# A change to a kernel

A Trainium2 kernel in raw Bass. Each change is traced through the code before it is run; then its result is given, and at the end why.

## The inputs

From the reference program:

~~~python
kernel_name = 'mk_gnn_ffn_d1_gnn_r8_6712c6'
~~~

The reference program's inputs, by name, type and shape:

~~~text
x: float32 [12500, 256]
src: int32 [200000]
dst: int32 [200000]
edge_weight: float32 [200000]
L0_gnn_W: float32 [256, 256]
L0_gnn_b: float32 [256]
L0_ffn_W_gat: float32 [256, 16]
L0_ffn_att_src: float32 [4, 4]
L0_ffn_att_dst: float32 [4, 4]
L0_ffn_b_gat: float32 [16]
L0_ffn_ln_gamma: float32 [16]
L0_ffn_ln_beta: float32 [16]
L0_ffn_W1: float32 [4, 256, 512]
L0_ffn_b1: float32 [4, 512]
L0_ffn_W2: float32 [4, 512, 256]
L0_ffn_b2: float32 [4, 256]
L0_ffn_edge_index: int32 [2, 131072]
~~~

## The kernel

This version passes the check below. Parts that the changes do not touch are left out, as marked.

~~~python
from contextlib import ExitStack
import concourse.bass as bass
from concourse import mybir
F32 = mybir.dt.float32
BF16 = mybir.dt.bfloat16
I32 = mybir.dt.int32
ALU = mybir.AluOpType
ACT = mybir.ActivationFunctionType
AX_X = mybir.AxisListType.X
ds = bass.ds
P = 128
NODES = 12500
FEAT = 256
TILES = -(-NODES // P)
NPAD = TILES * P
FULL_TILES = NODES // P
LAST_ROWS = NODES - FULL_TILES * P
CH = 7
# ... lines 19 to 22 left out
GT = 4
GROUPS = -(-ETILES // GT)
EBLOCKS = -(-ETILES // P)
ECOLS = EBLOCKS * P
# ... lines 27 to 29 left out
HALVES = FEAT // P
GEDGES = 131072
GCOLS = GEDGES // P
KEY_SHIFT = 14
KEY_TOP = 1 << 28
HCOLS = 16
HPIECES = GCOLS // HCOLS
STRIP = 4
HEADS, EXPERTS = 4, 4
HID = 2 * FEAT
HE = HEADS * EXPERTS
FB = HID // P
PAIRS = TILES // 2
N2 = 2 * P
TERMS = [0, 88, TILES]
SPREAD_BEFORE = 22
BLOCK = 128
# ... lines 47 to 52 stand in the diff
SLOPE = 0.2
class Shared:
    pass
class Count:
    def __init__(self, eng, sem, start=0):
        self.eng, self.sem, self.n = eng, sem, start
    def inc(self, ins):
        self.n += 1
        return ins.then_inc(self.sem, 1)
    def done(self, ins):
        self.inc(ins)
        self.eng.wait_ge(self.sem, self.n)
def build(nc, x, src, dst, edge_weight, W, b, W_gat, att_src, att_dst, b_gat, gamma, beta,
# ... lines 66 to 70 left out
    m.x1_dram = dram("x1_dram", (NPAD, FEAT))
    m.y_dram = dram("y_dram", (NPAD, EXPERTS, FEAT))
# ... lines 73 to 76 left out
    with ExitStack() as top:
        def sem(name):
            return top.enter_context(nc.semaphore(name))
        def keep(name, shape, dt=F32):
            return top.enter_context(nc.sbuf_tensor(name, shape, dt))
        m.ident = keep("ident", [P, P])
# ... lines 83 to 85 left out
        m.src_sorted = keep("src_sorted", [P, GCOLS], I32)
        m.seg_keep = keep("seg_keep", [P, GCOLS])
        m.dst_first = keep("dst_first", [P, 1], I32)
        m.first_end = keep("first_end", [P, 1], I32)
        m.link = keep("link", [P, 2])
        m.first_pos = keep("first_pos", [P, TILES], I32)
        m.last_pos = keep("last_pos", [P, TILES], I32)
        m.has_edges = keep("has_edges", [P, TILES])
        m.node_row = keep("node_row", [P, TILES, ROWF])
        m.node_dst = keep("node_dst", [P, TILES, HEADS])
# ... lines 96 to 107 stand in the diff
            m.dst_t = sb("dst_t", [P, ECOLS])
            m.src_t = sb("src_t", [P, ECOLS], I32)
            m.ew_t = sb("ew_t", [P, ECOLS])
            m.step_group = sb("step_group", [P, STEPS], I32)
            m.step_tile = sb("step_tile", [P, STEPS], I32)
            m.step_code = sb("step_code", [P, STEPS], I32)
            m.step_base = sb("step_base", [P, STEPS])
            m.group_end = sb("group_end", [P, GROUPS], I32)
            m.rows = sb("rows", [P, RING, GT, FEAT])
            m.g_stats = sb("g_stats", [P, RING, GT, 6])
            m.g_mv = sb("g_mv", [P, RING, GT, 2])
            m.g_shift = sb("g_shift", [P, RING, GT])
            m.s_got = [sem(f"rows_gathered{k}") for k in range(RING)]
            m.s_gst, m.s_gvar, m.s_gstd = sem("a_group_stats"), sem("a_group_var"), sem("a_group_std")
            m.s_grcp, m.s_gscale, m.s_gn = sem("a_group_reciprocal"), sem("a_group_scale"), sem("a_group_normed")
# ... lines 123 to 128 stand in the diff
    for j in range(GT):
        q = v.bn_stats(m.g_stats[:, g, j, :], m.rows[:, g, j, :])
    q.then_inc(m.s_gst, 1)
    v.wait_ge(m.s_gst, g + 1)
    for j in range(GT):
# ... lines 134 to 144 left out
def group_normalise(act, m, g):
    act.wait_ge(m.s_gscale, g + 1)
    for j in range(GT):
        q = act.activation(m.rows[:, g, j, :], m.rows[:, g, j, :], ACT.Identity,
                           scale=m.g_mv[:, g, j, 1:2], bias=m.g_shift[:, g, j:j + 1])
    q.then_inc(m.s_gn, 1)
def layernorm_and_plan(nc, sem, x, src, dst, ew, feats, m):
    with ExitStack() as ctx:
        def sb(name, shape, dt):
# ... lines 154 to 171 stand in the diff
        gi, gf, ge = part[:, 0:GROUPS].bitcast(I32), part[:, GROUPS:2 * GROUPS], part[:, 2 * GROUPS:3 * GROUPS]
        last = part[:, 3 * GROUPS:3 * GROUPS + STEPS].bitcast(I32)
        giota = m.seg_keep[:, 0:STEPS]
        odd = m.seg_keep[:, STEPS:2 * STEPS].bitcast(I32)
        gend = sb("gend", [P, 4], F32)
        passed = spent[:, 0:4 * STEPS].rearrange("p (q s) -> p q s", q=4)
        gdiag = spent[:, 4 * STEPS:4 * STEPS + 4 * P].rearrange("p (q n) -> p q n", q=4)
        stepf = spent[:, 4 * STEPS + 4 * P:6 * STEPS + 4 * P].rearrange("p (q s) -> p q s", q=2)
        turn = ctx.enter_context(nc.psum_tensor("turn", [P, 2, 2048], F32))
# ... lines 181 to 183 left out
        s_xin, s_out = m.s_load, m.s_store
        s_scale = sem("a_scale")
        s_clear = sem("a_x_cleared")
        s_var, s_std, s_norm = sem("a_var"), sem("a_std"), sem("a_norm")
        s_rcp = sem("a_reciprocal")
        s_v, s_t, s_ev = sem("a_statistics"), sem("a_turned"), sem("a_turn_read")
# ... lines 190 to 197 left out
        def tile_of(n, t):
            return xlast[:] if n == END and t == CH - 1 else xin[n % XB][:, t, :]
        def edges(eng, a, t, s):
            eng.dma_start(t[:, 0:EBLOCKS - 1, :], a[0:main].rearrange("(b q e) -> q b e", q=P, e=P)).then_inc(s, 16)
            eng.dma_start(t[0:rest, EBLOCKS - 1, :],
                          a[main:main + rest * P].rearrange("(q e) -> q e", e=P)).then_inc(s, 16)
# ... lines 204 to 210 stand in the diff
            def load(n):
                k = n % XB
                if n == END:
                    sp.dma_start(xin[k][:, 0:CH - 1, :], x_tiles[:, n * CH:FULL_TILES, :]).then_inc(s_xin[k], 16)
                    sp.wait_ge(s_clear, 1)
                    sp.dma_start(xlast[0:LAST_ROWS, :], x[FULL_TILES * P:NODES, :]).then_inc(s_xin[k], 16)
                else:
                    sp.dma_start(xin[k], x_tiles[:, n * CH:(n + 1) * CH, :]).then_inc(s_xin[k], 16)
            def store(n):
                k = n % XB
                sp.wait_ge(s_norm, n + 1)
                if n == END:
                    sp.dma_start(f_tiles[:, n * CH:TILES - 1, :], xin[k][:, 0:CH - 1, :]).then_inc(s_out[k], 16)
                    sp.dma_start(f_tiles[:, TILES - 1, :], xlast[:]).then_inc(s_out[k], 16)
                else:
                    sp.dma_start(f_tiles[:, n * CH:(n + 1) * CH, :], xin[k]).then_inc(s_out[k], 16)
            sp.wait_ge(s_raw0, 1)
            edges(sp, src, raw_i[:, 1], s_raw[0])
            for n in range(XB):
                load(n)
            for n in range(CHUNKS):
                store(n)
                if 1 <= n <= CHUNKS - XB:
                    sp.wait_ge(s_out[n - 1], 16)
                    load(n - 1 + XB)
            for k in range(XB):
                sp.wait_ge(s_out[k], m.stores[k])
        @block.gpsimd
        def _(pool):
# ... lines 240 to 247 left out
            pool.memset(xlast[:], 0.0).then_inc(s_clear, 1)
# ... lines 249 to 255 left out
            pool.affine_select(out=last_sel[:], in_=last_sel[:], compare_op=ALU.not_equal, fill=1.0,
                               base=1 - P, pattern=[[0, P]], channel_multiplier=1).then_inc(s_const, 1)
            pool.wait_ge(s_ev, 1)
            for g in range(RING):
                if g == RING - 4:
                    pool.wait_ge(s_ev, 2)
                for j in range(GT):
                    pool.indirect_dma_start(m.rows[:, g, j, :], None, x,
                                            bass.IndirectOffsetOnAxis(ap=m.src_t[:, g * GT + j:g * GT + j + 1], axis=0)
                                            ).then_inc(m.s_got[g], 16)
        @block.scalar
        def _(act):
            act.wait_ge(s_raw0, 3)
            edges(act, dst, raw_i[:, 0], s_raw[1])
            edges(act, ew, raw_f[:, 2], s_raw[2])
            def deviation(n):
                k = n % XB
                act.wait_ge(s_var, n + 1)
                act.activation(rstd[:, k, :], mv[:, k, :, 1], ACT.Sqrt, bias=m.eps[:, 0:1]).then_inc(s_std, 1)
            def normalise(n):
                k = n % XB
                act.wait_ge(s_scale, n + 1)
                for t in range(CH):
                    q = act.activation(tile_of(n, t), tile_of(n, t), ACT.Identity,
                                       scale=rstd[:, k, t:t + 1], bias=shift[:, k, t:t + 1])
                q.then_inc(s_norm, 1)
            act.wait_ge(s_const, 1)
            deviation(0)
            for n in range(CHUNKS):
                if n + 1 < CHUNKS:
                    deviation(n + 1)
                g = n - (CHUNKS - PRE_DONE)
                if g >= 0:
                    group_deviation(act, m, g)
                normalise(n)
                if g >= 0:
                    group_normalise(act, m, g)
        @block.vector
        def _(v):
            c = Count(v, s_edge)
            def statistics(n):
                k = n % XB
                v.wait_ge(s_xin[k], (n // XB) * 16 + (32 if n == END else 16))
                for t in range(CH):
                    q = v.bn_stats(stats[:, k, t, :], tile_of(n, t))
                q.then_inc(s_v, 1)
                v.wait_ge(s_v, n + 1)
# ... lines 303 to 305 left out
            def scale(n):
# ... lines 307 to 312 left out
            def turned(n, t):
                v.wait_ge(s_t, n + 1)
                c.done(v.tensor_copy(t[:], turn[:, n % 2, 0:ECOLS]))
                v.sem_inc(s_ev, 1)
            def plan_groups():
# ... lines 318 to 336 left out
                v.sem_inc(s_ev, 1)
# ... lines 338 to 381 left out
        def _(pe):
            pe.wait_ge(s_const, 5)
            for n, a in enumerate((1, 0, 2)):
                if n < 2:
                    pe.wait_ge(s_edge, (1, 3)[n])
                else:
                    pe.wait_ge(s_raw[2], 3 * 16)
                    pe.wait_ge(s_ev, 1)
                for q in range(EBLOCKS):
                    t = pe.transpose(turn[:, n % 2, q * P:(q + 1) * P], raw_f[:, a, q, :], m.ident[:])
                t.then_inc(s_t, 1)
            pe.wait_ge(s_ev, 2)
            pe.matmul(turn[:, 1, 0:GROUPS], last_sel[:], m.dst_t[:, GT - 1:GROUPS * GT:GT],
                      start=True, stop=True).then_inc(s_t, 1)
            pe.wait_ge(s_ev, 4)
            for q in range(4):
                w = min(P, GROUPS - q * P)
                t = pe.matmul(turn[:, 0, 0:STEPS], m.ones[0:w, :], passed[0:w, q, :], start=(q == 0), stop=(q == 3))
            t.then_inc(s_t, 1)
# ... lines 401 to 404 left out
def weighted_sums(nc, sem, feats, edge_index, x, W, b, W_gat, att_src, att_dst, W1, b1, W2, b2, m):
    XS = 4
    with ExitStack() as ctx:
        def sb(name, shape, dt=F32):
# ... lines 409 to 448 stand in the diff
        psTS, psX, psH, psC = pb("sums_and_xc_turned"), pb("x1_product"), pb("h_product"), pb("counts")
        psS, psY = psTS[:, 0:FEAT], psTS[:, FEAT:2 * FEAT]
# ... lines 451 to 453 left out
        s_got = m.s_got
        s_past = sem("b_past")
        s_rel, s_hot, s_mm = sem("b_rel"), sem("b_hot_ready"), sem("b_step_multiplied")
# ... lines 457 to 468 left out
        block = ctx.enter_context(nc.Block())
# ... lines 470 to 493 left out
        def _(sp):
            sp.dma_start(key_i[0], edge_index[1, :].rearrange("(p j) -> p j", p=P)).then_inc(s_ei, 16)
            sp.dma_start(key_i[1], edge_index[0, :].rearrange("(p j) -> p j", p=P)).then_inc(s_ei, 16)
            sp.dma_start(w_raw[:], W.rearrange("(o p) i -> p o i", p=P)).then_inc(s_w, 16)
# ... lines 498 to 508 left out
            for e in range(EXPERTS):
                sp.dma_start(m.b2r[:, e, :], b2[e:e + 1, :].to_broadcast([P, FEAT])).then_inc(s_experts, 16)
            with nc.allow_non_contiguous_dma(reason="a bias of 8 KB, once"):
                for e in range(EXPERTS):
                    sp.dma_start(m.b1c[:, e, :], b1[e, :].rearrange("(k p) -> p k", p=P)).then_inc(s_experts, 16)
            sp.wait_ge(s_pc, PC)
            flat = m.adst_first.rearrange("(q p n) c -> q p (n c)", q=8, p=P)
            for q in range(8):
                sp.dma_start(flat[q], zeros[:]).then_inc(s_zo, 16)
            for g in range(RING):
                sp.wait_ge(m.s_gn, g + 1)
                sp.sem_inc(s_ready, 1)
            with sp.Fori(1, full_rounds) as i:
                for k in range(RING):
                    sp.wait_ge(s_got[k], i * (16 * GT) + 16 * GT)
                    sp.sem_inc(s_ready, 1)
            for k in range(left):
                sp.wait_ge(s_got[k], (full_rounds + 1) * 16 * GT)
                sp.sem_inc(s_ready, 1)
            sp.wait_ge(s_experts, 16 * (HALVES + FB + 2 * EXPERTS))
# ... lines 529 to 536 left out
        def _(pool):
            def gather(g):
                for j in range(GT):
                    pool.indirect_dma_start(rows[:, g % RING, j, :], None, feats,
                                            bass.IndirectOffsetOnAxis(ap=m.src_t[:, g * GT + j:g * GT + j + 1], axis=0)
                                            ).then_inc(s_got[g % RING], 16)
            def refill(g):
                end = pool.value_load(m.group_end[0:1, g - RING:g - RING + 1], min_val=1, max_val=STEPS)
                pool.wait_ge(s_mm, end)
                pool.sem_inc(s_past, 1)
                gather(g)
# ... lines 548 to 559 left out
            c.inc(pool.affine_select(out=shift_dn[:], in_=shift_dn[:], compare_op=ALU.not_equal, fill=1.0,
                                     base=1, pattern=[[-1, P]], channel_multiplier=1))
# ... lines 562 to 572 left out
        def _(act):
            def load(d, slot):
                if isinstance(d, int) and d == TILES - 1:
                    act.dma_start(xs[0:LAST_ROWS, slot, :], x[FULL_TILES * P:NODES, :]).then_inc(s_xin, 16)
                else:
                    act.dma_start(xs[:, slot, :], x[0:FULL_TILES * P, :].rearrange("(t p) f -> t p f", p=P)[
                        ds(d, 1), :, :].rearrange("t p f -> p (t f)")).then_inc(s_xin, 16)
            def tile(j, r):
# ... lines 581 to 587 left out
                if not real or 2 <= j < TILES + 2:
                    n = j - 2
                    if not real or n >= 2:
                        act.wait_ge(s_x1o[par], j * 8 - (16 + 8 * par))
                        act.sem_inc(s_past, 1)
# ... lines 593 to 595 left out
                    act.sem_inc(s_past, 1)
                    act.mul(m.mean[:, ds(n, 1)], m.mean[:, ds(n, 1)], -1.0 / FEAT).then_inc(s_a, 1)
                    act.dma_start(m.x1_dram.rearrange("(t p) f -> t p f", p=P)[ds(n, 1), :, :].rearrange(
                        "t p f -> p (t f)"), x1[:, par, :]).then_inc(s_x1o[par], 16)
                    act.wait_ge(s_a, j * 2 - 2)
                    act.sem_inc(s_past, 1)
# ... lines 602 to 613 left out
            act.sem_inc(s_evac, 1)
# ... lines 615 to 619 left out
            act.copy(w_t[:], psX[:, :].rearrange("p (k o) -> p k o", k=HALVES)).then_inc(s_wte, 1)
# ... lines 621 to 630 left out
            def deviation(q):
                a, b = TERMS[q], TERMS[q + 1]
                act.activation(std[:, a:b], m.rstd[:, a:b], ACT.Sqrt, bias=m.eps[:, 0:1], scale=1.0 / FEAT
                               ).then_inc(s_std, 1)
# ... lines 635 to 644 left out
        def _(pe):
# ... lines 646 to 674 left out
            def step(s, r):
# ... lines 676 to 681 left out
                t.then_inc(s_mm, 1)
# ... lines 683 to 687 left out
            def count(q):
# ... lines 689 to 724 left out
        def _(v):
            c = Count(v, s_s)
            def one_hots(s, r, first=False):
                g = v.value_load(m.step_group[0:1, ds(s, 1)], min_val=0, max_val=GROUPS - 1)
                if not first:
                    v.wait_ge(s_mm, s - (XS - 1))
# ... lines 731 to 783 left out
            def sort_piece(n, buf):
# ... lines 785 to 795 left out
                if 9 <= n < PIECES - 1:
                    v.sem_inc(s_turn, 1)
                return buf
            def sort_end(buf):
# ... lines 800 to 814 left out
                v.sem_inc(s_turn, 1)
# ... lines 816 to 827 left out
            def hots(q):
# ... lines 829 to 836 left out
                v.sem_inc(s_hh, 1)
            def positions():
                v.wait_ge(s_hm, HPIECES + 1)
                c.done(v.tensor_copy(cnt[:], psC[:, 0:TILES]))
                v.sem_inc(s_cnt, 1)
# ... lines 842 to 851 left out
                v.sem_inc(s_pos, 1)
            def terms(q):
# ... lines 854 to 862 left out
                for k, o in enumerate((m.node_row[:, a:b, HE:ROWF], m.node_dst[:, a:b, :])):
# ... lines 864 to 867 left out
                    v.sem_inc(s_row, 1)
# ... lines 869 to 876 left out
            for n in range(UNITS):
                with v.Fori(CUT[n], CUT[n + 1]) as u:
                    for r in range(XS):
                        one_hots(u * XS + r, r)
# ... lines 881 to 886 left out
                    buf = sort_piece(n, buf)
                if n == PIECES - 1:
                    sort_end(buf)
# ... lines 890 to 895 stand in the diff
            return ctx.enter_context(nc.sbuf_tensor(name, shape, dt))
        NBUF = 3
        w1, w2, b1c, b2r = m.w1, m.w2, m.b1c, m.b2r
        xd = sb("d_x", [P, 2, 2, FEAT])
        yn = sb("d_y", [P, 2, FEAT])
        yt = sb("d_yt", [P, 2, HALVES, N2])
        hid = sb("hid", [P, 2, FB, N2])
        yo = sb("yo", [P, EXPERTS, 2, FEAT])
        got = sb("got", [P, NBUF, BLOCK, STATE])
# ... lines 905 to 923 left out
        psO = [ctx.enter_context(nc.psum_tensor(f"d_expert{n}", [P, 2, FEAT], F32)) for n in range(2)]
        psY = ctx.enter_context(nc.psum_tensor("d_y_turned", [P, HALVES, N2], F32))
        psE = ctx.enter_context(nc.psum_tensor("e_turn", [P, 512], F32))
# ... lines 927 to 929 left out
        s_l1, s_hid, s_l2, s_yo = sem("d_l1"), sem("d_hidden_ready"), sem("d_l2"), sem("d_out_ready")
        s_st = [sem(f"d_stored{e}") for e in range(EXPERTS)]
        s_got = [sem(f"d_gathered{k}") for k in range(NBUF)]
# ... lines 933 to 938 stand in the diff
        by_expert = lambda a: a.rearrange("p (h x) -> p h x", x=EXPERTS)
        head = [ch // EXPERTS if ch < HE else ch - HE for ch in range(ROWF)]
        state_rows = m.state_dram.rearrange("(p j) c -> p j c", p=P)
        special = {SPREAD_PAIR} | set(BLOCK_PAIR) | {i + 1 for i in BLOCK_PAIR}
        def pairs_in_order(eng, pair):
            i = 1
            while i < PAIRS:
                n = i
                while n + 1 < PAIRS - 2 and n not in special and n + 1 not in special:
# ... lines 948 to 953 left out
                else:
                    for k in range(2):
                        pair(i + k, (i + k) % 2)
                    i += 2
        block = ctx.enter_context(nc.Block())
        @block.sync
        def _(sp):
            sp.wait_ge(m.s_sc, 16 * TILES)
            sp.dma_start(adst[:], m.adst_first.rearrange("(p j) h -> p j h", p=P)).then_inc(s_ad, 16)
            for b in range(BLOCKS):
# ... lines 964 to 973 stand in the diff
                k = b % NBUF
                if b >= NBUF:
                    pool.wait_ge(s_kept[k], b // NBUF * 16)
                for j in range(BLOCK):
                    pool.indirect_dma_start(got[:, k, j, 0:ROWF], None, m.row_dram,
# ... lines 979 to 984 stand in the diff
                                    bass.IndirectOffsetOnAxis(ap=m.first_end[:], axis=0)).then_inc(s_row, 16)
            pool.wait_ge(s_merged, 1)
            pool.indirect_dma_start(m.state_dram, bass.IndirectOffsetOnAxis(ap=m.first_end[:], axis=0),
                                    row[:], None).then_inc(s_put, 16)
            pool.wait_ge(s_put, 16)
        @block.scalar
        def _(act):
            def load(i, k):
                act.dma_start(xd[:, k, :, :], m.x1_dram.rearrange("(t p) f -> p t f", p=P)[:, ds(i * 2, 2), :]
                              ).then_inc(s_x[k], 16)
# ... lines 995 to 1003 left out
            def store(n, e, i):
                act.wait_ge(s_yo, n + 1)
                act.dma_start(m.y_dram.rearrange("(t p) e f -> p t e f", p=P)[:, ds(i * 2, 2), e, :], yo[:, e, :, :]
                              ).then_inc(s_st[e], 16)
            def exponentials(b):
# ... lines 1009 to 1011 left out
                act.activation(by_head(rows[:, :, HE:ROWF]), logit[:], ACT.Exp).then_inc(s_a, 1)
                act.copy(by_head(rows[:, :, ROWF:STATE]), mx[:, :, 1:BLOCK + 1]).then_inc(s_a, 1)
            def pair(i, k, first=False):
                fixed = isinstance(i, int)
                for e in range(EXPERTS):
                    hidden(i * EXPERTS + e, e, first=first and e < 2)
                    if e == 0 and not (fixed and i >= PAIRS - 2):
                        load(i + 2, k)
                    if e >= 1:
                        store(i * EXPERTS + (e - 1), e - 1, i)
                    elif not first:
                        store(i * EXPERTS - 1, EXPERTS - 1, i - 1)
                if fixed and i in BLOCK_PAIR:
                    exponentials(BLOCK_PAIR.index(i))
# ... lines 1026 to 1036 left out
            for e in range(EXPERTS):
                act.wait_ge(s_st[e], 16 * PAIRS)
        @block.tensor
        def _(pe):
# ... lines 1041 to 1069 left out
            def pair(i, k, first=False):
                for e in range(EXPERTS):
                    if e == 2 and not (isinstance(i, int) and i == PAIRS - 1):
                        turn(i + 1)
                    layer1(i, k, i * EXPERTS + e, e, first=first and e < 2)
                    if e >= 1:
                        layer2(i * EXPERTS + (e - 1), e - 1, first=first and e < 3)
                    elif not first:
                        layer2(i * EXPERTS - 1, EXPERTS - 1)
            def turn_tail(n, w):
# ... lines 1080 to 1084 left out
                pe.transpose(psB[:, 0:w], carried[0:w, 0:P], m.ident[0:w, 0:w]).then_inc(s_t, 1)
# ... lines 1086 to 1096 left out
        def _(v):
            c = Count(v, s_v)
            def outs(n, e, i, first=False):
                v.wait_ge(s_l2, n + 1)
                if not first:
                    v.wait_ge(s_st[e], i * 16)
                v.tensor_tensor(yo[:, e, :, :], psO[e % 2][:], b2r[:, e:e + 1, :].to_broadcast([P, 2, FEAT]),
                                ALU.add).then_inc(s_yo, 1)
            def normalise(i, k):
                v.wait_ge(s_x[k], (i // 2) * 16 + 16 if isinstance(i, int) else i * 8 + (16 - 8 * k))
# ... lines 1107 to 1112 left out
            def out_of_psum(i, k):
                v.wait_ge(s_ty, i + 1)
                v.tensor_copy(yt[:, k, :, :], psY[:]).then_inc(s_yt, 1)
# ... lines 1116 to 1125 left out
            def maxima(b):
                rows = got[:, b % NBUF, :, :]
                j = slice(b * BLOCK, (b + 1) * BLOCK)
                v.wait_ge(s_got[b % NBUF], 16 * BLOCK * (b // NBUF + 1))
# ... lines 1130 to 1138 left out
                v.sem_inc(s_go, 1)
            def messages(b):
                rows = got[:, b % NBUF, :, :]
                keep = m.seg_keep[:, b * BLOCK:(b + 1) * BLOCK]
# ... lines 1143 to 1149 left out
            def sums(b, start, stop):
# ... lines 1151 to 1154 left out
            def block_end(b):
                c.done(v.tensor_copy(last[:], got[:, b % NBUF, BLOCK - 1, 0:ROWF]))
                v.sem_inc(s_fin, 1)
# ... lines 1158 to 1173 left out
            def pair(i, k, first=False):
                fixed = isinstance(i, int)
                more = not (fixed and i == PAIRS - 1)
                if more:
                    normalise(i + 1, 1 - k)
                for e in range(EXPERTS):
                    outs(i * EXPERTS + e, e, i, first=first)
                    if e == 1 and more:
                        out_of_psum(i + 1, 1 - k)
                    if fixed:
                        slot(i, e)
            def carry(n, w, start, op0, op1):
                v.sem_inc(s_ask, 1)
# ... lines 1187 to 1191 left out
                v.sem_inc(s_ask, 1)
# ... lines 1193 to 1219 left out
            v.sem_inc(s_go, 1)
# ... lines 1221 to 1231 left out
            v.sem_inc(s_go, 1)
# ... lines 1233 to 1236 left out
            c.inc(v.tensor_copy(row[:, ROWF:STATE], row_max[:]))
            c.done(v.tensor_tensor(row[:, 0:ROWF], row[:, 0:ROWF], cin[:, 1, :], ALU.add))
            v.sem_inc(s_merged, 1)
def combine(nc, sem, b_gat, gamma, beta, out, m):
    with ExitStack() as ctx:
# ... lines 1242 to 1253 stand in the diff
        e0 = sb("e0", [P, T, HEADS])
        w1 = sb("f_w1", [P, T, HEADS])
        w0 = e0
        num = sb("num", [P, T, HE])
        tmp = sb("f_tmp", [P, T, HE])
        vec = sb("vec", [P, 3, HE])
# ... lines 1260 to 1318 stand in the diff
                                            bass.IndirectOffsetOnAxis(ap=m.last_pos[:, t:t + 1], axis=0),
                                            bounds_check=GEDGES - 1, oob_is_err=False).then_inc(s_got[part], 16)
        @block.scalar
        def _(act):
            def weights(n):
                a, b = PART[n], PART[n + 1]
                act.wait_ge(s_go, 3 * n + 1)
                act.activation(w1[:, a:b, :], w1[:, a:b, :], ACT.Exp).then_inc(s_a, 1)
                act.activation(w0[:, a:b, :], w0[:, a:b, :], ACT.Exp).then_inc(s_a, 1)
            def deviation(n):
                a, b = PART[n], PART[n + 1]
                act.wait_ge(s_go, 3 * n + 2)
                act.activation(one[:, 1, a:b], one[:, 1, a:b], ACT.Sqrt, bias=m.eps[:, 0:1]).then_inc(s_a, 1)
            def gate(n):
# ... lines 1333 to 1342 stand in the diff
            wide = lambda a: a.rearrange("p t (h x) -> p t h x", x=EXPERTS)
            c.done(v.tensor_tensor(e0[:], m.node_row[:, :, HE:ROWF], m.node_dst[:], ALU.add))
            c.done(v.scalar_tensor_tensor(e0[:], e0[:], SLOPE, e0[:], ALU.mult, ALU.max))
            c.done(v.tensor_scalar(one[:, 0, :], m.has_edges[:], BIG, -BIG, ALU.mult, ALU.add))
            def gates(part):
                a, b = PART[part], PART[part + 1]
                n4 = [P, b - a, HEADS]
                heads4 = lambda q: q[:, :, :, None].to_broadcast(n4 + [EXPERTS])
                per16 = lambda q: q[:, :, None].to_broadcast([P, b - a, HE])
                row = lambda n: vec[:, n:n + 1, :].to_broadcast([P, b - a, HE])
                has4 = m.has_edges[:, a:b, None].to_broadcast(n4)
                v.wait_ge(s_got[part], 16 * (b - a))
# ... lines 1355 to 1359 left out
                v.sem_inc(s_go, 1)
                v.wait_ge(s_a, 4 * part + 2)
# ... lines 1362 to 1370 left out
                v.wait_ge(s_c, 48)
# ... lines 1372 to 1378 left out
                v.sem_inc(s_go, 1)
                v.wait_ge(s_a, 4 * part + 3)
# ... lines 1381 to 1396 left out
                c.done(v.tensor_reduce(one[:, 3, a:b], sc[:, a:b, :], AX_X, ALU.max))
                c.done(v.tensor_tensor(ge[:, a:b, :], sc[:, a:b, :], one[:, 3, a:b][:, :, None].to_broadcast([P, b - a, EXPERTS]), ALU.subtract))
                v.sem_inc(s_go, 1)
                v.wait_ge(s_a, 4 * part + 4)
                c.done(v.tensor_tensor(ge[:, a:b, :], ge[:, a:b, :], rank[:, a:b, :], ALU.mult))
# ... lines 1402 to 1431 stand in the diff
def kernel(**inputs):
    import numpy as _np
    import concourse.bacc as _bacc
# ... lines 1435 to 1446 left out
~~~

## The check

Each version is built for the chip and then run in the instruction-level simulator with its race detector on. The run must end, and the outputs must be finite and agree with the reference within bounds. A version can fail by a data race, a semaphore race, a deadlock, NaN or inf, wrong values, a read of memory that it has not written, or a refusal by the build. The simulator fills memory that was never written with NaN and refuses most reads of bytes that still belong to an earlier tile. The race detector takes semaphore waits and drains, with what follows from them, as order. Queue order serves between TensorE's matmuls and transposes, except in the row-tile case below; on another engine it does not order a compute instruction's write after an earlier compute instruction's read, whatever the distance. It also counts as data races, when nothing orders them, two engines on one PSUM bank and 32-partition quadrant, reads included; two matmuls from different row tiles of one tiling mode into one bank and quadrant; and two Pool instructions in which different Q7 cores both read or both write the same 16 partitions, the cores being counted from each operand's start partition. A wait on an engine's compute instruction covers its earlier compute instructions. Most reads of SBUF or PSUM bytes last written under another tensor's name are refused, padding included.

## Change 1, to the kernel above

~~~diff
--- before.py
+++ after.py
@@ -47,6 +47,8 @@
 BLOCKS = GCOLS // BLOCK
 SPREAD_PAIR = 7
 BLOCK_PAIR = [11, 15, 21, 27, 33, 39, 45]
+SLOTS = 14
+AHEAD = 4
 ROWF = HE + HEADS
 STATE = HE + 2 * HEADS
 BIG = 1.5e38
@@ -96,12 +98,20 @@
         m.mean = keep("mean", [P, TILES])
         m.rstd = keep("rstd_all", [P, TILES])
         m.shift = keep("shift", [P, TILES])
-        m.w1 = keep("w1", [P, HALVES, EXPERTS, HID])
-        m.w2 = keep("w2", [P, FB, EXPERTS, FEAT])
-        m.b1c = keep("b1c", [P, EXPERTS, FB])
-        m.b2r = keep("b2r", [P, EXPERTS, FEAT])
-        m.s_load = [sem(f"tile_loaded{k}") for k in range(10)]
-        m.s_store = [sem(f"tile_stored{k}") for k in range(10)]
+        m.s_load = [sem(f"tile_loaded{k}") for k in range(SLOTS)]
+        m.s_store = [sem(f"tile_stored{k}") for k in range(SLOTS)]
+        layers = top.enter_context(ExitStack())
+        def weights(name, shape):
+            return layers.enter_context(nc.sbuf_tensor(name, shape, F32))
+        m.plan = keep("edge_plan", [P, 3 * ECOLS])
+        m.ns = m.plan[:, 0:TILES * STATE].rearrange("p (t c) -> p t c", c=STATE)
+        m.ys_ahead = keep("ys_ahead", [P, AHEAD, 2, EXPERTS, FEAT])
+        m.xs_ahead = m.plan[:, TILES * STATE:TILES * STATE + AHEAD * 2 * FEAT].rearrange(
+            "p (k t f) -> p k t f", t=2, f=FEAT)
+        m.w1 = weights("w1", [P, HALVES, EXPERTS, HID])
+        m.w2 = weights("w2", [P, FB, EXPERTS, FEAT])
+        m.b1c = weights("b1c", [P, EXPERTS, FB])
+        m.b2r = weights("b2r", [P, EXPERTS, FEAT])
         with ExitStack() as part1:
             def sb(name, shape, dt=F32):
                 return part1.enter_context(nc.sbuf_tensor(name, shape, dt))
@@ -123,6 +133,7 @@
             layernorm_and_plan(nc, sem, x, src, dst, edge_weight, feats, m)
             weighted_sums(nc, sem, feats, edge_index, x, W, b, W_gat, att_src, att_dst, W1, b1, W2, b2, m)
         attention_and_experts(nc, sem, m)
+        layers.close()
         combine(nc, sem, b_gat, gamma, beta, out, m)
 def group_statistics(v, m, g):
     v.wait_ge(m.s_got[g], 16 * GT)
@@ -154,18 +165,19 @@
             return ctx.enter_context(nc.sbuf_tensor(name, shape, dt))
         XB = 8
         LENT = 2
-        own = sb("xin", [P, XB - 2 * LENT, CH, FEAT], F32)
+        own = [m.ys_ahead[:, q].rearrange("p t e f -> p (t e f)")[:, 0:CH * FEAT].rearrange("p (t f) -> p t f", f=FEAT)
+               for q in range(XB - 2 * LENT)]
         xlast = sb("x_last", [P, FEAT], F32)
         lent_w = [a[:].rearrange("p a b c -> p (a b c)")[:, q * CH * FEAT:(q + 1) * CH * FEAT].rearrange(
             "p (t f) -> p t f", f=FEAT) for a in (m.w1, m.w2) for q in range(LENT)]
-        xin = lent_w + [own[:, q, :, :] for q in range(XB - 2 * LENT)]
+        xin = lent_w + own
         stats = sb("stats", [P, XB, CH, 6], F32)
         mv = sb("mv", [P, XB, CH, 2], F32)
         rstd = sb("rstd", [P, XB, CH], F32)
         shift = sb("a_shift", [P, XB, CH], F32)
         raw_i = m.rows[:].rearrange("p r t f -> p (r t f)")[:, (RING - 4) * GT * FEAT:(RING - 4) * GT * FEAT + 2 * ECOLS
                                                             ].bitcast(I32).rearrange("p (a b e) -> p a b e", a=2, e=P)
-        spent = sb("raw", [P, 3 * ECOLS], F32)
+        spent = m.plan
         raw_f = spent[:].rearrange("p (a b e) -> p a b e", a=3, e=P)
         last_sel = sb("last_sel", [P, P], F32)
         part = m.node_row[:].rearrange("p t c -> p (t c)")
@@ -204,7 +216,7 @@
             eng.dma_start(t[rest:rest + 1, EBLOCKS - 1, 0:tail],
                           a[main + rest * P:EDGES].rearrange("(q e) -> q e", q=1)).then_inc(s, 16)
         m.loads = m.stores = [16 * (len(range(k, CHUNKS, XB)) + (k == END % XB)) if k < XB else 0
-                              for k in range(10)]
+                              for k in range(SLOTS)]
         block = ctx.enter_context(nc.Block())
         @block.sync
         def _(sp):
@@ -409,40 +421,47 @@
             return ctx.enter_context(nc.sbuf_tensor(name, shape, dt))
         def pb(name, cols=512):
             return ctx.enter_context(nc.psum_tensor(name, [P, cols], F32))
+        plan_used = [0]
+        def lent(n):
+            a = plan_used[0]
+            plan_used[0] = a + n
+            return m.plan[:, a:a + n]
         rows = m.rows
         rel = sb("rel", [P, XS, GT])
-        hot = sb("hot", [P, XS, GT, P])
-        key = [m.seg_keep[:], m.src_sorted[:].bitcast(F32), sb("key", [P, GCOLS])[:]]
+        hot = m.ys_ahead[:, 0].rearrange("p t e f -> p (t e f)").rearrange("p (r j n) -> p r j n", j=GT, n=P)
+        key = [m.seg_keep[:], m.src_sorted[:].bitcast(F32), lent(GCOLS)]
         key_i = [m.seg_keep[:].bitcast(I32), m.src_sorted[:], key[2].bitcast(I32)]
         sign = sb("sign", [P, 2])
         shift_dn = sb("shift_dn", [P, P])
         lastd = sb("lastd", [P, 2])
         first = sb("first", [P, 2], I32)
-        w_raw = sb("w_raw", [P, HALVES, FEAT])
-        w_t = sb("w_t", [P, HALVES, FEAT])
+        w_raw = lent(HALVES * FEAT).rearrange("p (h f) -> p h f", f=FEAT)
+        w_t = lent(HALVES * FEAT).rearrange("p (h f) -> p h f", f=FEAT)
         wg = sb("wg", [P, HALVES, HE])
         brow = sb("brow", [1, FEAT])
         zero_b = sb("b_zeros", [1, FEAT], BF16)
-        sums = sb("sums", [P, FEAT])
-        sums_t = sb("sums_t", [P, FEAT])
-        xs = sb("x_ring", [P, XS, FEAT])
-        x1 = sb("x1", [P, 2, FEAT])
-        xc = sb("xc", [P, FEAT])
-        xc_t = sb("xc_t", [P, FEAT])
-        squares = sb("squares", [P, FEAT])
-        lo = sb("lo", [P, GCOLS], BF16)
-        hi = sb("hi", [P, GCOLS], BF16)
-        hot_lo = sb("hot_lo", [P, 2, HCOLS, P], BF16)
-        hot_hi = sb("hot_hi", [P, 2, HCOLS, TILES], BF16)
-        di = hot_lo[:].rearrange("p n a b -> p (n a b)").bitcast(I32)[:, 0:GCOLS]
+        sums = lent(FEAT)
+        sums_t = lent(FEAT)
+        xs = m.ys_ahead[:, 3].rearrange("p t e f -> p (t e f)")[:, 0:XS * FEAT].rearrange("p (r f) -> p r f", f=FEAT)
+        x1 = lent(2 * FEAT).rearrange("p (h f) -> p h f", f=FEAT)
+        xc = lent(FEAT)
+        xc_t = lent(FEAT)
+        squares = lent(FEAT)
+        lo, hi = (m.ys_ahead[:, 3].rearrange("p t e f -> p (t e f)")[:, XS * FEAT:XS * FEAT + GCOLS].bitcast(BF16)
+                  [:, n * GCOLS:(n + 1) * GCOLS] for n in range(2))
+        hot_lo = m.ys_ahead[:, 1].rearrange("p t e f -> p (t e f)").bitcast(BF16)[:, 0:2 * HCOLS * P].rearrange(
+            "p (n a b) -> p n a b", n=2, b=P)
+        hot_hi = m.ys_ahead[:, 2].rearrange("p t e f -> p (t e f)").bitcast(BF16)[:, 0:2 * HCOLS * TILES].rearrange(
+            "p (n a b) -> p n a b", n=2, b=TILES)
+        di = hot_lo.rearrange("p n a b -> p (n a b)").bitcast(I32)[:, 0:GCOLS]
         iota_b = sb("iota_b", [P, P], BF16)
         before = sb("before", [P, P])
-        cnt = sb("cnt", [P, TILES])
-        tot = sb("tot", [P, TILES])
-        pos = sb("pos", [P, 2, TILES])
+        cnt = lent(TILES)
+        tot = lent(TILES)
+        pos = lent(2 * TILES).rearrange("p (n t) -> p n t", n=2)
         att = sb("att", [P, 2, HE])
-        prod = hot_lo[:].rearrange("p n a b -> p (n a b)").bitcast(F32)[:, 0:TILES * HE].rearrange("p (t c) -> p t c", c=HE)
-        zeros = sb("zeros", [P, 512])
+        prod = hot_lo.rearrange("p n a b -> p (n a b)").bitcast(F32)[:, 0:TILES * HE].rearrange("p (t c) -> p t c", c=HE)
+        zeros = lent(512)
         std = sb("std_all", [P, TILES])
         psA = pb("node_sums", 1024)
         psT = pb("turned", GCOLS)
@@ -890,6 +909,10 @@
             v.wait_ge(s_w, 16 * 5)
             for q in range(len(TERMS) - 1):
                 terms(q)
+def load_pair(eng, m, i, k, y, x):
+    eng.dma_start(y, m.y_dram.rearrange("(t p) e f -> p t e f", p=P)[:, 2 * i:2 * i + 2, :, :]
+                  ).then_inc(m.s_load[k], 16)
+    eng.dma_start(x, m.x1_dram.rearrange("(t p) f -> p t f", p=P)[:, 2 * i:2 * i + 2, :]).then_inc(m.s_load[k], 16)
 def attention_and_experts(nc, sem, m):
     with ExitStack() as ctx:
         def sb(name, shape, dt=F32):
@@ -933,6 +956,7 @@
         s_kept = [sem(f"d_states_stored{k}") for k in range(NBUF)]
         s_ad, s_af = sem("d_adst"), sem("d_adst_first")
         s_v, s_a, s_go, s_fin = sem("d_softmax_vector"), sem("d_softmax_scalar"), sem("d_ask_act"), sem("d_states_ready")
+        s_clear = sem("d_states_cleared")
         s_t, s_ask = sem("d_tail_turned"), sem("d_ask_pe")
         s_row, s_merged, s_put = sem("d_first_row"), sem("d_first_row_merged"), sem("d_first_row_stored")
         by_head = lambda a: a.rearrange("p j h -> p h j")
@@ -964,10 +988,16 @@
                 sp.wait_ge(s_fin, b + 1)
                 sp.dma_start(state_rows[:, b * BLOCK:(b + 1) * BLOCK, :], got[:, b % NBUF, :, :]
                              ).then_inc(s_kept[b % NBUF], 16)
+                if b == 0:
+                    for e in range(EXPERTS):
+                        sp.wait_ge(s_st[e], 16 * AHEAD)
+                    for k in range(AHEAD):
+                        load_pair(sp, m, k, k, m.ys_ahead[:, k], m.xs_ahead[:, k])
         @block.gpsimd
         def _(pool):
             for t in range(SPREAD_BEFORE, TILES):
                 spread(pool, m, t)
+            pool.memset(m.ns, 0.0).then_inc(s_clear, 1)
             pool.indirect_dma_start(adfirst[:], None, m.adst_dram,
                                     bass.IndirectOffsetOnAxis(ap=m.dst_first[:], axis=0)).then_inc(s_af, 16)
             for b in range(BLOCKS):
@@ -979,6 +1009,7 @@
                                             bass.IndirectOffsetOnAxis(
                                                 ap=m.src_sorted[:, b * BLOCK + j:b * BLOCK + j + 1], axis=0)
                                             ).then_inc(s_got[k], 16)
+            pool.wait_ge(s_clear, 1)
             for k in range(NBUF):
                 pool.wait_ge(s_kept[k], 16 * len(range(k, BLOCKS, NBUF)))
             pool.indirect_dma_start(row[:], None, m.state_dram,
@@ -1242,12 +1273,13 @@
         def sb(name, shape, dt=F32):
             return ctx.enter_context(nc.sbuf_tensor(name, shape, dt))
         T = TILES
-        SLOTS = 10
-        ROUNDS = PAIRS // SLOTS
-        REST = PAIRS - ROUNDS * SLOTS
-        PART = [0, 2 * SLOTS, 4 * SLOTS, T]
+        PART = [0, 22, 44, 66, 88, T]
         PARTS = len(PART) - 1
-        ns = sb("ns", [P, T, STATE])
+        BY_VECTOR = [i for n in range(PARTS) for i in range(PART[n] // 2, PART[n + 1] // 2)
+                     if (i - PART[n] // 2) % (4 if n < PARTS - 1 else 2) == 0]
+        BY_TENSOR = [i for i in range(PAIRS) if i not in BY_VECTOR]
+        SUMS, DIAGS = 4, 3
+        ns = m.ns
         spare = [a[:, n * T * HEADS:(n + 1) * T * HEADS].rearrange("p (t h) -> p t h", h=HEADS)
                  for a in (m.seg_keep, m.src_sorted[:].bitcast(F32)) for n in range(2)]
         mxm, top_, den, rank = spare
@@ -1260,59 +1292,58 @@
         one = sb("one", [P, 4, T])
         sc = sb("sc", [P, T, EXPERTS])
         ge = sb("f_ge", [P, T, EXPERTS])
-        ys = sb("ys", [P, SLOTS, 2, EXPERTS, FEAT])
-        xs = sb("xs", [P, SLOTS, 2, FEAT])
-        s_c, s_clear = sem("f_const"), sem("f_states_cleared")
+        ys_more = sb("ys", [P, SLOTS - AHEAD, 2, EXPERTS, FEAT])
+        xs_more = sb("xs", [P, SLOTS - AHEAD, 2, FEAT])
+        diag = sb("gate_diagonals", [P, DIAGS, 2, EXPERTS, P])
+        psum = [ctx.enter_context(nc.psum_tensor(f"f_sum{n}", [P, 2, FEAT], F32)) for n in range(SUMS)]
+        s_c = sem("f_const")
         s_got = [sem(f"f_gathered{n}") for n in range(PARTS)]
         s_v, s_go, s_a = sem("f_vector"), sem("f_ask_act"), sem("f_act")
         s_in, s_out, in0, out0 = m.s_load, m.s_store, m.loads, m.stores
-        s_done = sem("f_pair_done")
-        y_t = m.y_dram.rearrange("(t p) e f -> p t e f", p=P)
-        x1_t = m.x1_dram.rearrange("(t p) f -> p t f", p=P)
+        s_gates = sem("f_gates_ready")
+        s_dg, s_mm = sem("f_diagonals"), sem("f_pair_summed")
+        s_done_v, s_done_t = sem("f_vector_pair_done"), sem("f_tensor_pair_done")
         out_t = out[0:FULL_TILES * P, :].rearrange("(t p) f -> p t f", p=P)
+        def y_of(i):
+            k = i % SLOTS
+            return m.ys_ahead[:, k] if k < AHEAD else ys_more[:, k - AHEAD]
+        def x_of(i):
+            k = i % SLOTS
+            return m.xs_ahead[:, k] if k < AHEAD else xs_more[:, k - AHEAD]
+        def loaded(i):
+            return in0[i % SLOTS] + 32 * (i // SLOTS + 1)
         block = ctx.enter_context(nc.Block())
         @block.sync
         def _(sp):
+            for k in range(AHEAD, SLOTS // 2):
+                load_pair(sp, m, k, k, y_of(k), x_of(k))
             for n, a in enumerate((b_gat, gamma, beta)):
                 sp.dma_start(vec[:, n, :], a.rearrange("(o c) -> o c", o=1).to_broadcast([P, HE])).then_inc(s_c, 16)
-            def load(i, k):
-                sp.dma_start(ys[:, k, :, :, :], y_t[:, ds(i * (2 * SLOTS) + 2 * k, 2), :, :]).then_inc(s_in[k], 16)
-                sp.dma_start(xs[:, k, :, :], x1_t[:, ds(i * (2 * SLOTS) + 2 * k, 2), :]).then_inc(s_in[k], 16)
-            def store(i, k):
-                sp.wait_ge(s_done, i * SLOTS + (k + 1))
-                if isinstance(i, int) and i * SLOTS + k == PAIRS - 1:
-                    sp.dma_start(out_t[:, T - 2, :], xs[:, k, 0, :]).then_inc(s_out[k], 16)
-                    sp.dma_start(out[FULL_TILES * P:NODES, :], xs[0:LAST_ROWS, k, 1, :]).then_inc(s_out[k], 16)
+            for k in range(SLOTS // 2, SLOTS):
+                load_pair(sp, m, k, k, y_of(k), x_of(k))
+            def store(i):
+                k = i % SLOTS
+                if i in BY_VECTOR:
+                    sp.wait_ge(s_done_v, BY_VECTOR.index(i) + 1)
                 else:
-                    sp.dma_start(out_t[:, ds(i * (2 * SLOTS) + 2 * k, 2), :], xs[:, k, :, :]).then_inc(s_out[k], 16)
-            def refill(i, k):
-                sp.wait_ge(s_out[k], i * 16 + out0[k])
-                load(i, k)
-            def round_(i):
-                fixed = isinstance(i, int)
-                for k in range(SLOTS):
-                    if fixed and i * SLOTS + k >= PAIRS:
-                        return
-                    store(i, k)
-                    if k >= 2 and not (fixed and (i + 1) * SLOTS + k - 2 >= PAIRS):
-                        refill(i + 1, k - 2)
-                    if k < 2 and not (fixed and (i == 0 or (i + 1) * SLOTS + k - 2 >= PAIRS)):
-                        refill(i, SLOTS + k - 2)
+                    sp.wait_ge(s_done_t, BY_TENSOR.index(i) + 1)
+                if i == PAIRS - 1:
+                    sp.dma_start(out_t[:, T - 2, :], x_of(i)[:, 0, :]).then_inc(s_out[k], 16)
+                    sp.dma_start(out[FULL_TILES * P:NODES, :], x_of(i)[0:LAST_ROWS, 1, :]).then_inc(s_out[k], 16)
+                else:
+                    sp.dma_start(out_t[:, 2 * i:2 * i + 2, :], x_of(i)).then_inc(s_out[k], 16)
+            def refill(i):
+                k = i % SLOTS
+                sp.wait_ge(s_out[k], out0[k] + 16 * (i // SLOTS))
+                load_pair(sp, m, i, k, y_of(i), x_of(i))
+            for i in range(PAIRS):
+                store(i)
+                if 0 <= i - 2 < PAIRS - SLOTS:
+                    refill(i - 2 + SLOTS)
             for k in range(SLOTS):
-                if k == SLOTS // 2:
-                    sp.wait_ge(s_got[0], 16 * PART[1])
-                load(0, k)
-            round_(0)
-            with sp.Fori(1, ROUNDS - 1) as i:
-                round_(i)
-            round_(ROUNDS - 1)
-            round_(ROUNDS)
-            for k in range(SLOTS):
-                sp.wait_ge(s_out[k], 16 * (ROUNDS + (k < REST) + (k == REST - 1)) + out0[k])
+                sp.wait_ge(s_out[k], out0[k] + 16 * (len(range(k, PAIRS, SLOTS)) + (k == (PAIRS - 1) % SLOTS)))
         @block.gpsimd
         def _(pool):
-            pool.memset(ns[:], 0.0).then_inc(s_clear, 1)
-            pool.wait_ge(s_clear, 1)
             for part in range(PARTS):
                 for t in range(PART[part], PART[part + 1]):
                     pool.indirect_dma_start(ns[:, t, :], None, m.state_dram,
@@ -1333,10 +1364,53 @@
                 a, b = PART[n], PART[n + 1]
                 act.wait_ge(s_go, 3 * n + 3)
                 act.activation(ge[:, a:b, :], ge[:, a:b, :], ACT.Exp).then_inc(s_a, 1)
-            for n in range(PARTS):
+            def diagonals(j):
+                tile = 2 * BY_TENSOR[j]
+                if j >= DIAGS:
+                    act.wait_ge(s_mm, j - DIAGS + 1)
+                for t in range(2):
+                    for e in range(EXPERTS):
+                        q = act.activation(diag[:, j % DIAGS, t, e, :], m.ident[:], ACT.Identity,
+                                           scale=sc[:, tile + t, e:e + 1])
+                q.then_inc(s_dg, 1)
+            def out_of_psum(j):
+                act.wait_ge(s_mm, j + 1)
+                act.copy(x_of(BY_TENSOR[j]), psum[j % SUMS][:]).then_inc(s_done_t, 1)
+            def summed(n, start, stop):
+                first = sum(i < PART[n] // 2 for i in BY_TENSOR)
+                count = sum(i < PART[n + 1] // 2 for i in BY_TENSOR) - first
+                if start == 0:
+                    act.wait_ge(s_gates, n + 1)
+                for j in range(first + start, first + min(stop, count)):
+                    diagonals(j)
+                    if j > 0:
+                        out_of_psum(j - 1)
+            weights(0)
+            deviation(0)
+            gate(0)
+            for n in range(1, PARTS):
+                summed(n - 1, 0, 3)
                 weights(n)
+                summed(n - 1, 3, 5)
                 deviation(n)
+                summed(n - 1, 5, 7)
                 gate(n)
+                summed(n - 1, 7, PAIRS)
+            summed(PARTS - 1, 0, PAIRS)
+            out_of_psum(len(BY_TENSOR) - 1)
+        @block.tensor
+        def _(pe):
+            for j, i in enumerate(BY_TENSOR):
+                pe.wait_ge(s_in[i % SLOTS], loaded(i))
+                pe.wait_ge(s_dg, j + 1)
+                if j >= SUMS:
+                    pe.wait_ge(s_done_t, j - SUMS + 1)
+                for t in range(2):
+                    pe.matmul(psum[j % SUMS][:, t, :], m.ident[:], x_of(i)[:, t, :], start=True, stop=False)
+                    for e in range(EXPERTS):
+                        q = pe.matmul(psum[j % SUMS][:, t, :], diag[:, j % DIAGS, t, e, :], y_of(i)[:, t, e, :],
+                                      start=False, stop=(e == EXPERTS - 1))
+                q.then_inc(s_mm, 1)
         @block.vector
         def _(v):
             c = Count(v, s_v)
@@ -1402,30 +1476,24 @@
                 c.done(v.tensor_reduce(one[:, 3, a:b], ge[:, a:b, :], AX_X, ALU.add))
                 c.done(v.reciprocal(one[:, 3, a:b], one[:, 3, a:b]))
                 c.done(v.tensor_tensor(sc[:, a:b, :], ge[:, a:b, :], one[:, 3, a:b][:, :, None].to_broadcast([P, b - a, EXPERTS]), ALU.mult))
-            def pair(i, k, base, apart=True):
-                v.wait_ge(s_in[k], i * 32 + (32 + in0[k]))
+            def pair(i, apart):
+                v.wait_ge(s_in[i % SLOTS], loaded(i))
+                base = c.n
                 for n in range(2 * EXPERTS):
                     e, t = n // 2, n % 2
                     if n >= 2 or (apart and n == 1):
-                        v.wait_ge(s_v, (i * SLOTS + k) * LINKS + (base + n - (not apart)))
-                    q = v.scalar_tensor_tensor(xs[:, k, t, :], ys[:, k, t, e, :],
-                                               sc[:, ds(i * (2 * SLOTS) + (2 * k + t), 1), e],
-                                               xs[:, k, t, :], ALU.mult, ALU.add)
-                    if n < LINKS:
-                        q.then_inc(s_v, 1)
-                q.then_inc(s_done, 1)
-            LINKS = 2 * EXPERTS - 1
+                        v.wait_ge(s_v, base + n - (not apart))
+                    q = v.scalar_tensor_tensor(x_of(i)[:, t, :], y_of(i)[:, t, e, :], sc[:, 2 * i + t, e:e + 1],
+                                               x_of(i)[:, t, :], ALU.mult, ALU.add)
+                    if n < 2 * EXPERTS - 1:
+                        c.inc(q)
+                q.then_inc(s_done_v, 1)
             for part in range(PARTS):
                 gates(part)
-                first = PART[part] // (2 * SLOTS)
-                stop = PART[part + 1] // (2 * SLOTS)
-                base = c.n
-                c.n += (stop - first) * SLOTS * LINKS
-                with v.Fori(first, stop) as i:
-                    for k in range(SLOTS):
-                        pair(i, k, base - first * SLOTS * LINKS, apart=part < PARTS - 1)
-            for k in range(REST):
-                pair(ROUNDS, k, base - first * SLOTS * LINKS, apart=False)
+                v.sem_inc(s_gates, 1)
+                for i in BY_VECTOR:
+                    if PART[part] <= 2 * i < PART[part + 1]:
+                        pair(i, apart=part < PARTS - 1)
 _INS = ["x", "src", "dst", "edge_weight", "L0_gnn_W", "L0_gnn_b", "L0_ffn_W_gat", "L0_ffn_att_src",
         "L0_ffn_att_dst", "L0_ffn_b_gat", "L0_ffn_ln_gamma", "L0_ffn_ln_beta", "L0_ffn_W1", "L0_ffn_b1",
         "L0_ffn_W2", "L0_ffn_b2", "L0_ffn_edge_index"]
~~~

### Trace

**Step 1, hunks in order.**
- Constants: SLOTS 14, AHEAD 4.
- build: 14 load and 14 store semaphores, kept `edge_plan` and `ys_ahead`, views `ns` and `xs_ahead`; w1, w2, b1c and b2r go to a stack closed before combine.
- layernorm: four `own` slots become views of ys_ahead; `spent` becomes m.plan.
- m.loads and m.stores get 14 entries.
- weighted_sums: many tensors become slices of plan or ys_ahead.
- load_pair is new. In attention, SP preloads pairs 0 to 3, and Pool memsets ns with s_clear.
- combine: five parts, pairs split between VectorE and TensorE, four PSUM tiles, `diag`, new semaphores, unrolled loops.

**Step 2, does the plan hold its views?** EDGES is left out. The matmul `w = min(P, GROUPS - q * P)` for q up to 3 needs GROUPS of at least 385, so ETILES is at least 1537, EBLOCKS at least 13 and 3*ECOLS at least 4992. ns takes 98*24 = 2352 columns and xs_ahead 2048, ending at 4400. The lent slices are key 1024, w_raw 512, w_t 512, sums 256, sums_t 256, x1 512, xc, xc_t and squares 768, cnt, tot and pos 392, zeros 512: 4744 in total. All fit and are mutually disjoint.

**Step 3, ys_ahead slots, 2048 words each.** An own slot needs 7*256 = 1792. hot is 4*4*128 = 2048. hot_lo is 4096 bf16, exactly 2048 words. hot_hi is 3136 bf16. Slot 3 holds xs in 0:1024 and lo, hi in 1024:2048, which bitcasts to 2048 bf16 cut in two. No overlap. Reads stay under one tensor name. The last x tile loads 84 rows, and the rest of its xs slot holds earlier finite tiles, as slot 97 % 4 = 1 was filled before.

**Step 4, space in combine.** The printed keeps are ident 512, src_sorted and seg_keep 8192, small ones about 16, first_pos, last_pos and has_edges 1176, node_row 7840, node_dst 1568, mean, rstd and shift 1176: 20480. Plan adds 19968 at 13 blocks and ys_ahead 32768, giving 73216. Combine has e0 and f_w1 3136, num and tmp 12544, vec 192, one 1568, sc and ge 3136: 20576. ys_more is 81920, xs_more 20480, diag 12288. The sum is 208480 bytes against about 212992. Three keep lines are left out (ones and eps among them), with 4512 bytes for them; two or three [P, P] tensors fit. It is tight, and 14 blocks would add 1536. The totals for layernorm and attention cannot be formed from the printed lines; attention gains about 52 KiB, which remains a risk.

**Step 5, preload in attention.** SP waits `s_st[e], 16 * AHEAD`. VectorE's outs waits `s_st[e], i * 16` before refilling yo, so store i begins only after the earlier ones landed, and 64 means pairs 0 to 3 exactly. This sits after s_fin 1, produced near pair 11 or later, so no cycle arises. x1_dram was already read by Act's loads in this block. Targets are ys_ahead and plan columns 2352 to 4400, while the memset covers 0 to 2352. The zeros slice, 4232 to 4744, was a DMA source; the spreads that scatter onto the zeroed rows must follow s_zo, but that wait is left out.

**Step 6, ns clearing.** `pool.memset(m.ns, 0.0).then_inc(s_clear, 1)`, and Pool waits s_clear before its block ends. The combine gathers, on Pool, come later. Is anything in columns 0 to 2352 still read during attention? key, w_raw, w_t, sums and the start of sums_t belong to the previous block, and spread takes only m.

**Step 7, partition of pairs.** PART halves are 0, 11, 22, 33, 44, 49. VectorE takes 0, 4, 8, 11, 15, 19, 22, 26, 30, 33, 37, 41, 44, 46, 48: 15. TensorE takes 34, eight per part and then 45 and 47. Could padding rows poison a contraction, since 0 * NaN is NaN? Only tile 97 has padding, and pair 48 belongs to VectorE, so every contracted partition is a real node.

**Step 8, PSUM.** Each tile [P, 2, 256] fp32 is one bank, four in all. For t = 0 the identity product starts and four products accumulate; then t = 1 starts. The Trainium skill's PSUM page says first_mm clears bits over the whole bank and leaves data; t = 0 is already finished, so nothing is lost. diag[k, m] is sc on the diagonal, so each product is sc[m] * y[m], plus x from ident. PE at j >= 4 waits s_done_t j-3, which is the evacuation of j-4, so Act's read and PE's write never share a bank.

**Step 9, diag and x.** diagonals(j) waits s_mm j-2, pair j-3 finished: j = 3 waits 1, j = 33 waits 31. Act's copy to x_of waits s_mm j+1, after PE's read. SP stores after s_done_t. `sc` is read by Act after s_gates, which VectorE raises after a `c.done`. Part n+1's gates write other columns.

**Step 10, VectorE chain.** base = c.n. Apart: n = 1 waits base+1, n = 2 base+2. Not apart: n = 2 waits base+1 (n = 0 done), n = 3 base+2, n = 7 base+6. Each covers the last write of that t. Seven increments match c.inc.

**Step 11, load counts.** loaded(i) is in0 + 32*(i//14 + 1). Pair 14 on slot 0 refills at iteration 2 after out0 + 16, one store. Pair 48 on slot 6 refills at iteration 36 after out0 + 48: pairs 6, 20, 34. The end wait for slot 6 is four stores plus one, 80, matching the split final store.

**Step 12, deadlock?** A pair p is loaded after store(p-12). For n from 1 to 3, part n's last VectorE pair, 11n+8, needs store(11n-4), offset 7 of part n-1, tensor number 5 there; Act evacuates it after diagonals number 6, in `summed(n-1, 5, 7)`, before gate(n); part 4's last, 48, needs store(36), offset 3 of part 3, evacuated earlier still. VectorE finishes gates(n) through that gate and only then its pairs. The last pair of a part, offset 10, is evacuated only after the next part's first diagonals; its store at 11n-1 is needed first for load 11n+11, in part n+1, by when gates(n) has passed. PE's pair 11n-1 needs store(11n-13), evacuated in part n-2. For n = 1 everything up to 13 is preloaded. Act's s_a order of 2, 1, 1 per part matches VectorE's +2, +3, +4. The chain runs forward.

**Step 13, weighing.** No fault is found. The riskiest new access is the TensorE read of x and y through a contraction, closed for padding by `4 if n < PARTS - 1 else 2`, which leaves pair 48 with VectorE, and for PSUM by `pe.wait_ge(s_done_t, j - SUMS + 1)`. The remaining doubt is SBUF space. A pass is the forecast.

Verdict before the run: it passes the check (chance of passing: 80 in 100).

### Result

The version passed the check. It also gave the right result on a Trainium2 chip.

## Why change 1 passed

A near version was refused by the build:

~~~text
AssertionError: ran out of SBUF while allocating tensor xs (dt.float32[128, 12, 2, 256]); need 24576B, have 19456B (base=209888, top=229344)
  line 1512, in kernel: build(nc, *args, out)
  line 137, in build: combine(nc, sem, b_gat, gamma, beta, out, m)
  line 1296, in combine: xs_more = sb("xs", [P, SLOTS - AHEAD, 2, FEAT])
  line 1274, in sb: return ctx.enter_context(nc.sbuf_tensor(name, shape, dt))
~~~

From that version to this one:

~~~diff
--- before.py
+++ after.py
@@ -48,5 +48,5 @@
 SPREAD_PAIR = 7
 BLOCK_PAIR = [11, 15, 21, 27, 33, 39, 45]
-SLOTS = 16
+SLOTS = 14
 AHEAD = 4
 ROWF = HE + HEADS
~~~

The place that the near version's message names is SBUF in `combine`, which allocates `ys_more`, `xs_more` and `diag` beside the kept `edge_plan` and `ys_ahead`. `SLOTS = 14` keeps them inside.

The near version had `SLOTS = 16`, so its `ys_more` took 12 slots of 8192 bytes, 98304. The message puts the base at 209888 when `xs_more` asks for 24576, with the top at 229344 and 19456 left. Everything before `ys_more` therefore ends at 111584.

With 14 slots, `ys_more` is 81920, `xs_more` 20480 and `diag` 12288. The end is 226272, 3072 bytes under the top. Each slot costs 10240 bytes, so 15 slots would end at 236512 and not fit (not run).

`layers.close()` frees `w1`, `w2`, `b1c` and `b2r` before these allocations. The deciding rule, that a tensor must fit between the base at its allocation and the top, comes from the message. The Trainium skill's SBUF page gives about 208 KiB usable after a 16 KiB scratch. That agrees with the top if the scratch lies below the base, which is likely.

The trace in hindsight. The forecast was right. Step 4 decides the space question: its 208480 bytes recount correctly from the printed shapes. Its part before `ys_more`, 93792, lies 17792 below the message's 111584, likely the 16384-byte scratch plus 1408 bytes of left-out keeps and padding. That is inside the 4512 it allowed, so the space doubt is settled, with 3072 bytes spare. The room in the earlier phases, which it could not total, is settled by the pass as well. Step 13 called the contraction over padding the riskiest new access but held it closed, and left SBUF space as the remaining doubt; the near version broke on space. Step 4 rested on left-out keep lines and on 13 blocks; step 5 on a left-out wait behind the spreads and on the place of `s_fin`.

To carry over. When a change keeps large buffers alive into a phase and sizes that phase's rings by a slot count, add up every live tensor in bytes at the last allocation, including those allocated after the ring. Compute the cost per slot to see how much room the chosen count leaves.
